# A change to a kernel

A Trainium2 kernel in raw Bass. Each change is traced through the code before it is run; then its result is given, and at the end why.

## The inputs

The reference program's inputs, by name, type and shape:

~~~text
x: float32 [128, 64, 128]
ctx_1024: float32 [128, 64, 128]
mask_1x1xSxS2_ik0: int32 [1, 1, 64, 64]
L0_attn_Wq: float32 [128, 128]
L0_attn_Wk: float32 [128, 128]
L0_attn_Wv: float32 [128, 128]
L0_attn_Wo: float32 [128, 128]
L0_xattn_Wq: float32 [128, 128]
L0_xattn_bq: float32 [128]
L0_xattn_Wk: float32 [128, 128]
L0_xattn_bk: float32 [128]
L0_xattn_Wv: float32 [128, 128]
L0_xattn_bv: float32 [128]
L0_xattn_Wo: float32 [128, 128]
L0_xattn_bo: float32 [128]
L0_ffn_gate_W: float32 [8, 128]
L0_ffn_gate_b: float32 [8]
L0_ffn_wi_W: float32 [512, 128]
L0_ffn_wi_b: float32 [512]
L0_ffn_wo_W: float32 [128, 512]
L0_ffn_wo_b: float32 [128]
L0_ffn_lora_A: float32 [8, 4, 128]
L0_ffn_lora_B: float32 [8, 512, 4]
L1_attn_Wq: float32 [128, 128]
L1_attn_bq: float32 [128]
L1_attn_Wk: float32 [128, 32]
L1_attn_bk: float32 [32]
L1_attn_Wv: float32 [128, 32]
L1_attn_bv: float32 [32]
L1_attn_Wc: float32 [32, 64]
L1_attn_We: float32 [64, 32]
L1_attn_Wo: float32 [128, 128]
L1_attn_bo: float32 [128]
L1_attn_gamma: float32 [128]
L1_attn_beta: float32 [128]
L1_xattn_Wq: float32 [128, 128]
L1_xattn_Wkv: float32 [256, 128]
L1_xattn_Wout: float32 [128, 128]
L1_xattn_lna_g: float32 [128]
L1_xattn_lna_b: float32 [128]
L1_xattn_lnb_g: float32 [8]
L1_xattn_lnb_b: float32 [8]
L1_xattn_Wqh: float32 [8, 8]
L1_xattn_bqh: float32 [8]
L1_xattn_Wkh: float32 [8, 8]
L1_xattn_bkh: float32 [8]
L1_xattn_Wvh: float32 [8, 8]
L1_xattn_bvh: float32 [8]
L1_xattn_theta: float32 []
L1_xattn_threshold: float32 []
L1_xattn_factor: float32 []
L1_xattn_temp: float32 []
L1_ffn_cn_w1: float32 [128, 128]
L1_ffn_cn_b1: float32 [128]
L1_ffn_cn_w2: float32 [128, 64]
L1_ffn_cn_b2: float32 [64]
L1_ffn_cn_w3: float32 [64, 32]
L1_ffn_cn_b3: float32 [32]
L1_ffn_cn_w4: float32 [32, 1]
L1_ffn_cn_b4: float32 [1]
L1_ffn_gc_w1: float32 [128, 64]
L1_ffn_gc_b1: float32 [64]
L1_ffn_gc_w2: float32 [64, 32]
L1_ffn_gc_b2: float32 [32]
L1_ffn_gc_w3: float32 [32, 1]
L1_ffn_gc_b3: float32 [1]
L1_ffn_adaptive_range: float32 [1]
L2_attn_m1_in_w: float32 [512, 128]
L2_attn_m1_conv_w: float32 [256, 4]
L2_attn_m1_conv_b: float32 [256]
L2_attn_m1_xproj_w: float32 [40, 256]
L2_attn_m1_dt_w: float32 [256, 8]
L2_attn_m1_dt_b: float32 [256]
L2_attn_m1_Alog: float32 [256, 16]
L2_attn_m1_D: float32 [256]
L2_attn_m1_out_w: float32 [128, 256]
L2_attn_m2_in_w: float32 [512, 128]
L2_attn_m2_conv_w: float32 [256, 4]
L2_attn_m2_conv_b: float32 [256]
L2_attn_m2_xproj_w: float32 [40, 256]
L2_attn_m2_dt_w: float32 [256, 8]
L2_attn_m2_dt_b: float32 [256]
L2_attn_m2_Alog: float32 [256, 16]
L2_attn_m2_D: float32 [256]
L2_attn_m2_out_w: float32 [128, 256]
L2_attn_norm_g: float32 [128]
L2_attn_norm_b: float32 [128]
L2_attn_ffn_g: float32 [128]
L2_attn_ffn_b: float32 [128]
L2_attn_ff1_w: float32 [512, 128]
L2_attn_ff1_b: float32 [512]
L2_attn_ff2_w: float32 [128, 512]
L2_attn_ff2_b: float32 [128]
L2_xattn_Wq: float32 [128, 512]
L2_xattn_Wk: float32 [128, 512]
L2_xattn_Wv: float32 [128, 512]
L2_xattn_Wo: float32 [512, 128]
L2_xattn_bo: float32 [128]
L2_ffn_w_router: float32 [128]
L2_ffn_W_qkv: float32 [384, 128]
L2_ffn_W_out: float32 [128, 128]
L2_ffn_g1: float32 [128]
L2_ffn_g2: float32 [128]
L2_ffn_W1: float32 [341, 128]
L2_ffn_W2: float32 [341, 128]
L2_ffn_W3: float32 [128, 341]
L3_attn_W_qkv: float32 [128, 4096]
L3_attn_W_out: float32 [2048, 128]
L3_xattn_wq_w: float32 [128, 128]
L3_xattn_wq_b: float32 [128]
L3_xattn_wk_w: float32 [128, 128]
L3_xattn_wk_b: float32 [128]
L3_xattn_wv_w: float32 [128, 128]
L3_xattn_wv_b: float32 [128]
L3_xattn_out_w: float32 [128, 128]
L3_xattn_out_b: float32 [128]
L3_ffn_router_w: float32 [128, 8]
L3_ffn_w1: float32 [8, 128, 256]
L3_ffn_w2: float32 [8, 256, 128]
~~~

## The kernel

This version passes the check below. Parts that the changes do not touch are left out, as marked.

~~~python
import math
from contextlib import ExitStack
import numpy as np
import concourse.bass as bass
from concourse import mybir
from concourse.alu_op_type import AluOpType as ALU
F32 = mybir.dt.float32
BF16 = mybir.dt.bfloat16
I32 = mybir.dt.int32
ACT = mybir.ActivationFunctionType
AX = mybir.AxisListType.X
P = 128
D = 128
S = 64
TPG = 4
GT = TPG * P
# ... lines 17 to 20 left out
        def sb(name, shape, dt=F32):
            return ctx.enter_context(nc.sbuf_tensor(name, shape, dt))
        self.nc, self.NG, self.NT = nc, groups, groups * TPG
        pad = self.NT + 2 * TPG
        self.X = sb("X", [P, pad, D])
        self.Y = sb("Y", [P, pad, D])
# ... lines 27 to 32 left out
        self.ident = sb("ident", [P, P])
# ... lines 34 to 42 left out
    def sb(self, name, shape, dt=F32):
        return self.ctx.enter_context(self.nc.sbuf_tensor(f"{self.name}_{name}", shape, dt))
    def ps(self, name, shape):
        return self.ctx.enter_context(self.nc.psum_tensor(f"{self.name}_{name}", shape, F32))
    def sem(self, name):
        self.sems.append(self.nc.alloc_semaphore(name=f"{self.name}_{name}"))
        return self.sems[-1]
def bc(ap, shape):
    return ap.to_broadcast(shape)
# ... lines 52 to 90 left out
    def __init__(self, C, sc, eps, second=None):
        self.C, self.eps, self.second = C, eps, second
        self.shifted, self.rooted = sc.sem("shifted_var"), sc.sem("rooted_var")
    def dve(self, dve):
        C, nc = self.C, self.C.nc
# ... lines 96 to 120 left out
        self.C, self.eps, self.mean_square = C, eps, mean_square
        self.shifted, self.rooted = sc.sem("shifted_var"), sc.sem("rooted_var")
    def dve(self, dve):
        C, nc = self.C, self.C.nc
# ... lines 125 to 142 left out
NH, HD = 16, 8
# ... lines 144 to 148 left out
def attn16_table(C, name, mode, W, kT_dram=None):
    nc = C.nc
    rope, mask, rank = mode == "rope", mode == "mask", mode == "rank"
    cross = mode in ("ctx", "mask")
    UC = UT * P
# ... lines 154 to 157 left out
        sb, ps, sem = sc.sb, sc.ps, sc.sem
# ... lines 159 to 175 left out
        xn, xnT = sb("xn", [P, UT, D]), sb("xnT", [P, 2, UC])
# ... lines 177 to 204 left out
        out_done, out_read, scaled, begun = sem("out_done"), sem("out_read"), sem("scaled"), sem("begun")
# ... lines 206 to 693 left out
def attn16_linear(C, name, W):
    nc = C.nc
    UC = UT * P
# ... lines 697 to 701 left out
        sb, ps, sem = sc.sb, sc.ps, sc.sem
# ... lines 703 to 706 left out
        both, bv32w = sb("both", [32, D]), sb("bv32w", [32, P])
        wk, wv, bk, bv = sb("wk", [P, D]), sb("wv", [P, D]), sb("bk", [P, 1]), sb("bv", [P, D])
        xn, xnT = sb("xn", [P, 2, UT, D]), sb("xnT", [P, 2, UC])
# ... lines 710 to 727 left out
        out_done, out_read, scaled, begun = sem("out_done"), sem("out_read"), sem("scaled"), sem("begun")
# ... lines 729 to 991 left out
        self.C, self.nc, self.bank, self.src, self.scale, self.shift = C, C.nc, bank, src, scale, shift
        self.xn, self.xnT = sc.sb("xn", [P, TPG, D]), sc.sb("xnT", [P, GT])
# ... lines 994 to 1021 left out
def rows(t, i):
    return t[:, bass.ds(i * TPG, TPG), :]
PAIR = 2 * TPG
# ... lines 1025 to 1031 left out
        loaded, begun = sc.sem("loaded"), sc.sem("begun")
# ... lines 1033 to 1076 left out
def gated_ffn(C, name, W):
# ... lines 1078 to 1080 left out
    NF = len(chunks)
    with ExitStack() as ctx:
        sc = Scope(nc, ctx, name)
        sb, ps, sem = sc.sb, sc.ps, sc.sem
# ... lines 1085 to 1088 left out
        ps_j, ps_o = ps("ps_j", [P, GT]), ps("ps_o", [P, GT])
# ... lines 1090 to 1153 left out
NE = 8
# ... lines 1155 to 1166 left out
def lora_ffn(C, name, W):
    nc = C.nc
    F = W["wi"].shape[1]
    NF = F // P
    R = W["B"].shape[0] // NF
# ... lines 1172 to 1174 left out
        sb, ps, sem = sc.sb, sc.ps, sc.sem
        wi, wo, ga, lb = sb("wi", [P, F]), sb("wo", [P, NF, D]), sb("ga", [P, NE + R]), sb("lb", [P, P])
        gb, wib, wob, falling = sb("gb", [P, NE]), sb("wib", [P, NF]), sb("wob", [P, D]), sb("falling", [P, NE])
        xn, xnT = sb("xn", [P, TPG, D]), sb("xnT", [P, 2, GT])
        logits, onehot = sb("logits", [P, TPG, NE]), sb("onehot", [P, TPG, NE])
        best, place = sb("best", [P, TPG]), sb("place", [P, TPG])
        low, lowT = sb("low", [P, TPG, NF, R]), sb("lowT", [P, GT])
        hid = sb("hid", [P, NF, GT])
        st, mv = sb("st", [P, TPG, 6]), sb("mv", [P, TPG, 2])
        ps_j, ps_o = ps("ps_j", [P, GT]), ps("ps_o", [P, GT])
# ... lines 1185 to 1190 left out
        begun = sem("begun")
# ... lines 1192 to 1275 left out
            def front(j):
                for p in range(TPG):
                    n = j * TPG + p
                    last = nc.vector.tensor_scalar(xn[:, p, :], C.X[:, n, :], C.RS[:, bass.ds(n, 1)],
                                                   C.NM[:, bass.ds(n, 1)], ALU.mult, ALU.add)
                last.then_inc(xn_ready, 1)
# ... lines 1282 to 1306 left out
def topk_ffn(C, name, W):
    nc = C.nc
    F = W["w1"].shape[2]
    NF = F // P
    with ExitStack() as ctx:
        sc = Scope(nc, ctx, name)
        sb, ps, sem = sc.sb, sc.ps, sc.sem
        w1, w2, wr = sb("w1", [P, NE, F]), sb("w2", [P, NE, NF, D]), sb("wr", [P, NE])
        falling = sb("falling", [P, NE])
        prob, rest = sb("prob", [P, TPG, NE]), sb("rest", [P, TPG, NE])
# ... lines 1317 to 1322 left out
        ps_j = ps("ps_j", [P, GT])
# ... lines 1324 to 1433 left out
def attn64(C, name, W, groups_of_heads, q_per_kv, kT_dram=None):
# ... lines 1435 to 1443 left out
    START = [("q", n, 0) for n in range(NJ)] + [("k", n, 0) for n in range(NK)] + [("v", n, 0) for n in range(NV)]
    START += [("q", n, 1) for n in range(2)]
    HALF0 = len(START) // 2
    MID = PER // 2
    PAIRS_ = 2 * HG
    NX = 2 * PAIRS_
    with ExitStack() as ctx:
        sc = Scope(nc, ctx, name)
        sb, ps, sem = sc.sb, sc.ps, sc.sem
# ... lines 1453 to 1457 left out
        xn, xnT = sb("xn", [P, TPG, D]), sb("xnT", [P, 2, GT])
# ... lines 1459 to 1465 left out
        ps_out, ps_j = ps("ps_out", [P, TPG, D]), ps("ps_j", [P, GT])
        spare = [ps_j[:], ps_o[:, 0, :], ps_o[:, 1, :], ps_t[:, 0, :], ps_t[:, 1, :]]
        bank = [ps_j[:]] + [ps_o[:, n, :] for n in range(MID - 1)] + [ps_j[:]] + [ps_t[:, n, :] for n in range(MID - 1)]
# ... lines 1469 to 1475 left out
        out_done, out_read, begun, scaled_rows = sem("out_done"), sem("out_read"), sem("begun"), sem("scaled_rows")
# ... lines 1477 to 1515 left out
            def hold():
                pe.sem_inc(begun, 1)
            def project(kind, n, g, hg, par, gpar, to):
                if kind == "q":
                    last = nc.tensor.matmul(to, wq[:, hg * NJ + n, :], xnT[:, gpar, :], start=True, stop=True)
                elif kind == "k":
                    last = nc.tensor.matmul(to, wk[:, hg * NK + n, :], kvb[:, gpar, :], start=True, stop=True)
                else:
                    for q in range(VSEQ):
                        for half in range(2):
                            last = nc.tensor.matmul(
                                to[HW * half:HW * half + HW, q * NK * HW:(q + 1) * NK * HW],
                                kvb[:, gpar, (n * VSEQ + q) * S:(n * VSEQ + q + 1) * S],
                                wv[:, half, hg * NK * HW:(hg + 1) * NK * HW], start=True, stop=True)
                last.then_inc(proj_done, 1)
# ... lines 1531 to 1660 left out
        def take_chunk(eng, copy, scaled, x, s, k):
            kind, n, ahead = chunks(s)[k]
            eng.wait_ge(proj_done, chunk_count(x, k))
            take(eng, copy, scaled, kind, n, (s // 2 + ahead) % 2, bank[k]).then_inc(taken[k % 2], 1)
        def take_start(eng, copy, scaled, odd):
            for n in range(odd, len(START), 2):
                kind, m, pp = START[n]
# ... lines 1668 to 1738 left out
        def _(dve):
# ... lines 1740 to 1744 left out
            def shift(x, s):
                out = s1[:, s % 2, :, :, :]
                raw = ps_s[:].rearrange("p a (t j k) -> p t a j k", t=UT, k=S)
                halves = out.rearrange("p t (j a) k -> p t a j k", a=2)
# ... lines 1749 to 1806 left out
def coupled_ffn(C, name, W):
    nc = C.nc
    NSET, NPAIR = 4, C.NG // 2
    PT, PC = 2 * TPG, 2 * GT
# ... lines 1811 to 1814 left out
    with ExitStack() as ctx:
        sc = Scope(nc, ctx, name)
        sb, ps, sem = sc.sb, sc.ps, sc.sem
# ... lines 1818 to 1821 left out
        perm, reach, pick = sb("perm", [P, P]), sb("reach", [P, 1]), sb("pick", [P, 2])
# ... lines 1823 to 1825 left out
        xn = sb("xn", [P, 2, PT, D])
# ... lines 1827 to 1829 left out
        bank = ps("bank", [P, NSET, 2, GT])
# ... lines 1831 to 1844 left out
        first = [j // NSET * STEPS + OFFSET[j % NSET] for j in range(NPAIR)]
# ... lines 1846 to 1852 left out
        def _(sp):
            for to, of in loads:
                sp.dma_start(to, of).then_inc(loaded, 16)
        @block.tensor
        def _(pe):
# ... lines 1858 to 1865 left out
            def global_layer(n, to, w, of):
                pe.wait_ge(g_act, n)
                nc.tensor.matmul(to, w, of, start=True, stop=True).then_inc(g_done, 1)
# ... lines 1869 to 1936 left out
        def _(act):
# ... lines 1938 to 1940 left out
            def enter(q, r):
                act.wait_ge(xT_done[q], r + 1)
                nc.scalar.activation(cur[:, q, :], bank[:, q, :, :].rearrange("p e n -> p (e n)"), ACT.Copy).then_inc(cur_ready[q], 1)
            def layer(q, done, l):
                act.wait_ge(l_done[q], done + 1)
                both = bank[:, q, :, :].rearrange("p e n -> p (e n)")
# ... lines 1947 to 1956 left out
            nc.scalar.activation(mean[:], bank[:, NSET - 1, 0, 0:NSEQ], ACT.Copy).then_inc(g_act, 1)
            for t in slots:
# ... lines 1959 to 1964 left out
                if t == 0:
                    act.wait_ge(g_done, 2)
                    nc.scalar.activation(gh0[:], bank[0:S, NSET - 1, 1, 0:NSEQ], ACT.Gelu, bias=gb0[:, 0:1]).then_inc(g_act, 1)
                if t == 1:
                    act.wait_ge(g_done, 3)
                    nc.scalar.activation(gh1[:], bank[0:32, NSET - 1, 0, 0:NSEQ], ACT.Gelu, bias=gb1[:, 0:1]).then_inc(g_act, 1)
                if t == 2:
                    act.wait_ge(g_done, 4)
                    nc.scalar.activation(gain[:], bank[:, NSET - 1, 1, 0:NSEQ], ACT.Tanh, scale=0.5, bias=gb2[:, 0:1]).then_inc(g_act, 1)
        @block.gpsimd
        def _(pool):
            pool.wait_ge(prepared, 1)
            for j in range(NPAIR):
                at = slice(j * PT, (j + 1) * PT)
# ... lines 1979 to 1985 left out
        def _(dve):
# ... lines 1987 to 2010 left out
            def leave(j, q, r):
                dve.wait_ge(back_done[q], r + 1)
                to = C.X[:, j * PT:(j + 1) * PT, :]
                tensor(to, bank[:, q, :, :].rearrange("p e (t d) -> p (e t) d", d=D), to, ALU.add).then_inc(back_read[q], 1)
# ... lines 2015 to 2031 left out
                    ts(gain[:], gain[:], reach7[:, 0:1], 0.1, ALU.mult, ALU.add)
                    dve.drain()
# ... lines 2034 to 2065 stand in the diff
        ps_j, ps_k = ps("ps_j", [P, GT]), ps("ps_k", [P, GT])
        bank = (ps_j, ps_k)
# ... lines 2068 to 2080 stand in the diff
        block = ctx.enter_context(nc.Block())
        loads = [(g, "g"), (be, "be"), (in_w, "in_w"), (taps, "taps"), (conv_b, "conv_b"), (xp, "xp"),
                 (dt_b, "dt_b"), (A, "A"), (Dp, "D"), (out_w, "out_w"), (pick_row, "pick_row")]
# ... lines 2084 to 2087 left out
        both = [P, NHF, GT]
        @block.sync
        def _(sp):
# ... lines 2091 to 2113 stand in the diff
            nc.gpsimd.memset(hT[:], 0.0).then_inc(prepared, 1)
            nc.gpsimd.memset(dBx[:], 0.0).then_inc(dBx_ready, FREE_STATES)
            pool.drain()
            def hold():
                pool.sem_inc(begun, 1)
            def multiply(to, one, other):
                return nc.gpsimd.tensor_tensor(to, one, other, ALU.mult)
            def state(j, s, par, in_prologue=False):
                slot = s // CHUNK % SLOTS
                if s % CHUNK == 0:
                    pool.wait_ge(B_loaded[slot], j * 32 + (s // FREE_STATES * 16 + 16))
# ... lines 2125 to 2132 stand in the diff
                    hold()
                    nc.gpsimd.tensor_tensor(dt[:, par, :, :], x[:], ln[:], ALU.add)
                elif s == 12:
                    pool.wait_ge(excess, j + 1)
                    hold()
                    nc.gpsimd.tensor_tensor(v[:], v[:], e[:], ALU.add)
                    pool.drain()
                elif s == 13:
                    multiply(v[:], v[:], r[:])
                    pool.drain()
                elif s == 14:
# ... lines 2144 to 2150 stand in the diff
            for s in range(AHEAD):
                state(0, s, 0, True)
            with pool.Fori(0, C.NG // 2) as pair:
# ... lines 2154 to 2159 stand in the diff
                        state(i + 1, s, 1 - par)
        @block.tensor
        def _(pe):
            pe.wait_ge(loaded, n_loaded)
            pe.wait_ge(prepared, n_prepared)
            def turn(j):
                pe.wait_ge(xn_ready, j + 1)
                for p in range(TPG):
                    to = ps_j[:, p * P:(p + 1) * P]
                    if first:
                        last = nc.tensor.transpose(to, xn[:, p, :], C.ident[:])
# ... lines 2171 to 2179 stand in the diff
                if step == 1:
                    last.then_inc(xs_done, 1)
            def gate(j, m):
                pe.wait_ge(x_ready, j + 1)
                nc.tensor.matmul(bank[m][:], in_w[:, DI + m * P:DI + (m + 1) * P], hT[:, :, NTAP - 1:], start=True,
                                 stop=True).then_inc(z_done, 1)
# ... lines 2186 to 2220 stand in the diff
                elif s == 7:
# ... lines 2222 to 2262 stand in the diff
        def _(act):
            if first:
                scales.act(act)
            act.wait_ge(loaded, n_loaded)
            nc.scalar.activation(A[:], A[:], ACT.Exp).then_inc(a_ready, 1)
            act.wait_ge(prepared, n_prepared)
            seqs = lambda t: t.rearrange("p (s n) -> p s n", n=S)[:, :, 1:]
            def exponentials():
                nc.scalar.preload_act_table_set("natural_log_exp_and_others")
# ... lines 2272 to 2287 left out
            def state(j, s, par):
                for m in range(NHF):
                    h = 2 * s + m
                    back = 3 if h >= 2 else 2
# ... lines 2292 to 2358 stand in the diff
                    for s in range(AHEAD, NS):
                        state(i, s, par)
# ... lines 2361 to 2368 stand in the diff
        def _(dve):
            if first:
                scales.dve(dve)
            nc.vector.memset(mark[:, 0:1], 0.0).then_inc(scaled, 1)
            dve.wait_ge(loaded, n_loaded)
            for k in range(NTAP):
# ... lines 2375 to 2414 stand in the diff
                    weigh(0, s - 1, False)
            with dve.Fori(0, C.NG // 2) as pair:
                for par in range(2):
                    i = pair * 2 + par
# ... lines 2419 to 2425 stand in the diff
                    dve.wait_ge(y_added, i * NS + NS)
                    nc.vector.tensor_tensor(q[:], sz[:, par, :, :], ps_y[:], ALU.mult).then_inc(y_ready, 1)
                    weigh(i + 1, 0)
                    scan(i + 1, 2)
                    weigh(i + 1, 1)
# ... lines 2431 to 2437 stand in the diff
    nc = C.nc
    with ExitStack() as ctx:
        sc = Scope(nc, ctx, name)
        xn, t = sc.sb("xn", [P, 2, PAIR, D]), sc.sb("t", [P, 2, PAIR, D])
# ... lines 2442 to 2469 left out
def gelu_ffn(C, name, W):
    nc = C.nc
    F = W["w1"].shape[1]
    NF = F // P
    with ExitStack() as ctx:
        sc = Scope(nc, ctx, name)
        sb, ps, sem = sc.sb, sc.ps, sc.sem
# ... lines 2477 to 2480 left out
        ps_j, ps_o, ps_h = ps("ps_j", [P, GT]), ps("ps_o", [P, GT]), ps("ps_h", [P, NF, GT])
# ... lines 2482 to 2490 left out
        def _(sp):
            for to, of in loads:
                sp.dma_start(to, of).then_inc(loaded, 16)
# ... lines 2494 to 2540 left out
FT = 16
# ... lines 2542 to 2548 left out
def focus_block(C, name, ctx_rows, W):
    nc = C.nc
    with ExitStack() as ctx:
        sc = Scope(nc, ctx, name)
        sb, ps, sem = sc.sb, sc.ps, sc.sem
# ... lines 2554 to 2601 left out
        sums_in, summed, y_ready, y_done, y_read, x_ready = (
            sem(n) for n in ("sums_in", "summed", "y_ready", "y_done", "y_read", "x_ready"))
        begun = sem("begun")
# ... lines 2605 to 2624 left out
        def _(sp):
            for r in range(4):
                for b in range(2):
                    at = (2 * r + b) * FT
                    sp.dma_start(xr[at:at + FT, :, :], C.X[S * b:S * b + FT, r:C.NT:4, :]).then_inc(rows_in[0], 16)
# ... lines 2630 to 2635 left out
            for r in range(4):
                for b in range(2):
                    at = (2 * r + b) * FT
# ... lines 2639 to 2642 left out
        def _(pe):
# ... lines 2644 to 2678 left out
            def project(ph, n):
                j, it, ch = job(ph, n)
                if it:
                    pe.wait_ge(cur_added, before(ph, n - ph["chunks"] + 1))
                    pe.wait_ge(kv_taken, j - ph["chunks"] + 1)
                elif ph["first"]:
                    pe.wait_ge(e_cur, 16 + ch * 2 + 2)
                    pe.wait_ge(e_vals, 8 + ch + 1)
                else:
                    pe.wait_ge(e_cur, 2 * ch + 2)
                    pe.wait_ge(e_vals, ch + 1)
                nc.tensor.matmul(ps_a[:, 0, :], centred_q[:], cur[ch], start=True, stop=True)
                nc.tensor.matmul(ps_a[:, 1, :], centred_k[:], keys[ch], start=True, stop=True).then_inc(qk_done, 1)
# ... lines 2692 to 2711 left out
            def scores(ph, n):
                j, _, _ = job(ph, n)
                pe.wait_ge(qk_ready, j + 1)
                for t in range(4):
                    for g in range(4):
                        pair = 4 * t + g
# ... lines 2718 to 2743 left out
            def weigh(ph, n):
                j, _, _ = job(ph, n)
                pe.wait_ge(pT_ready, 4 * j + 4)
                for t in range(4):
                    for g in range(4):
                        q = slice(t * P + 32 * g, t * P + 32 * g + 32)
                        for r in range(RG):
                            rr = slice(32 * r, 32 * r + 32)
                            nc.tensor.matmul(ps_a[rr, 0, q], vbd[:, 4 * t + g, r, :, :].rearrange("p h d -> p (h d)"), pT[:, r, q], start=True, stop=True,
                                             skip_group_check=True)
                for r in range(RG):
                    rr = slice(32 * r, 32 * r + 32)
                    last = nc.tensor.matmul(ps_a[rr, 1, :], vmask[:, 0:32], pT[:, r, :], start=True, stop=True)
                last.then_inc(out_done, 1)
# ... lines 2758 to 3038 left out
        def _(dve):
# ... lines 3040 to 3127 left out
            def shift(ph, n):
# ... lines 3129 to 3135 left out
                tt(wide(s1[:, j % 2, :, :]), wide(ps_s[:]), bc(mx[:].unsqueeze(3), [P, RG, 4 * HR, 32]),
                   ALU.subtract).then_inc(scores_read, 1)
# ... lines 3138 to 3228 left out
            for c in range(FCHUNKS):
                chosen(c, 0).then_inc(y_ready, 1)
# ... lines 3231 to 3252 left out
def constants():
# ... lines 3254 to 3277 left out
    bias = np.where(rel <= 0, slopes.astype(np.float32)[:, None, None] * rel, np.float32(-BIG))
    bias = bias.reshape(4, 2, 2, 2, S, S).transpose(0, 2, 1, 3, 4, 5).reshape(32, S, S)
    c["table_a3"] = twice(bias).reshape(P, 4, UH, S)
    perm = np.zeros((P, P), np.float32)
    quarter = np.arange(D // 4)
    for to, of, sign in ((0, 2, 1), (1, 3, -1), (2, 0, -1), (3, 1, 1)):
# ... lines 3284 to 3292 stand in the diff
    base = (200.0 * (10.0 ** (mel / 2595.0) - 1.0) / 1000.0).astype(np.float32)
    c["base"] = base[np.arange(P) % HD // 2].reshape(P, 1)
    head = np.kron(np.eye(NH), np.ones((HD, HD)))
# ... lines 3296 to 3307 left out
def layouts(v):
# ... lines 3309 to 3370 left out
    halves = lambda x: np.ascontiguousarray(x.reshape(NHF, P, -1).transpose(1, 0, 2))
    for d in ("m1", "m2"):
        m = lambda n: v[f"L2_attn_{d}_{n}"]
        a[d + "_in_w"] = np.ascontiguousarray(m("in_w").T)
        a[d + "_taps"] = np.ascontiguousarray(np.broadcast_to(m("conv_w").T[None], (P, NTAP, DI)))
# ... lines 3376 to 3384 stand in the diff
    a["m3_b1"], a["m3_b2"] = np.ascontiguousarray(v["L2_attn_ff1_b"].reshape(-1, P).T), row("L2_attn_ff2_b")
    a["m3_g"], a["m3_be"] = col("L2_attn_ffn_g"), col("L2_attn_ffn_b")
# ... lines 3387 to 3405 left out
def pick(A, prefix, /, **names):
    return {k: A[n if n in A else prefix + n][:] for k, n in names.items()}
def blocks(C, A):
# ... lines 3409 to 3429 left out
    def l1_ffn():
        names = [f"{k}{n}" for k, m in (("w", 4), ("b", 4), ("gw", 3), ("gb", 3)) for n in range(m)]
        coupled_ffn(C, "f1", pick(A, "f1_", perm="perm", reach="reach", pick="pick_mean", **{n: n for n in names}))
# ... lines 3433 to 3440 stand in the diff
        attn64(C, "c2", pick(A, "c2_", wq="wq", wk="wk", wv="wv", wo="wo", bo="bo"), 1, 1, A["ctxT"])
    def l3_attn():
# ... lines 3443 to 3449 left out
        C = Core(nc, ctx, groups)
# ... lines 3451 to 3455 left out
def kernel(**inputs):
# ... lines 3457 to 3461 left out
    A = {k[3:]: nc.dram_tensor(k, a.shape, mybir.dt.from_np(a.dtype), kind="ExternalInput").ap() for k, a in arrays.items()}
# ... lines 3463 to 3467 left out
~~~

## The check

Each version is built for the chip and then run in the instruction-level simulator with its race detector on. The run must end, and the outputs must be finite and agree with the reference within bounds. A version can fail by a data race, a semaphore race, a deadlock, NaN or inf, wrong values, a read of memory that it has not written, or a refusal by the build. The simulator fills memory that was never written with NaN and refuses most reads of bytes that still belong to an earlier tile. The race detector takes semaphore waits and drains, with what follows from them, as order. Queue order serves between TensorE's matmuls and transposes, except in the row-tile case below; on another engine it does not order a compute instruction's write after an earlier compute instruction's read, whatever the distance. It also counts as data races, when nothing orders them, two engines on one PSUM bank and 32-partition quadrant, reads included; two matmuls from different row tiles of one tiling mode into one bank and quadrant; and two Pool instructions in which different Q7 cores both read or both write the same 16 partitions, the cores being counted from each operand's start partition. A wait on an engine's compute instruction covers its earlier compute instructions. Most reads of SBUF or PSUM bytes last written under another tensor's name are refused, padding included.

## Change 1, to the kernel above

~~~diff
--- before.py
+++ after.py
@@ -2034,32 +2034,37 @@
 DI, NS, NTAP, DTR = 256, 16, 4, 8
 NHF = DI // P
 PADW = S + NTAP - 1
-def mamba(C, name, W, first, B_rows):
+def mamba(C, name, W, first, BC_rows, part_rows):
     nc = C.nc
     AHEAD = 3
     SLOTS, CHUNK, BX, HS = 4, 2, 4, 4
+    POOL_WEIGHS = (4, 9)
+    DVE_WEIGHS = [s for s in range(NS) if s not in POOL_WEIGHS]
+    NDW, NPW = len(DVE_WEIGHS), len(POOL_WEIGHS)
+    SKIPPED, SPLIT, PIECE = 6, 8, NS * GT // P
     FREE_HALVES, FREE_STATES, FREE_ROWS = 3, SLOTS * CHUNK, 1
     with ExitStack() as ctx:
         sc = Scope(nc, ctx, name)
         sb, ps, sem = sc.sb, sc.ps, sc.sem
         g, be = sb("g", [P, 1]), sb("be", [P, 1])
         in_w, taps = sb("in_w", [P, 2 * DI]), sb("taps", [P, NTAP, DI])
-        conv_b, xp = sb("conv_b", [P, NHF]), sb("xp", [P, NHF, P])
+        conv_b, xp = sb("conv_b", [P, NHF]), sb("xp", [P, NHF, 64])
         dt_w, dt_b = sb("dt_w", [P, DI]), sb("dt_b", [P, NHF])
         A, Dp = sb("A", [P, NHF, NS]), sb("Dp", [P, NHF])
         diagD, out_w = sb("diagD", [P, NHF, P]), sb("out_w", [P, NHF, D])
-        pick_row = sb("pick_row", [P, 2 * NS])
+        pick_row = sb("pick_row", [P, NS])
         sel = sb("sel", [P, NS, P], BF16)
         flip = sb("flip", [P, P])
-        xn, mark = sb("xn", [P, TPG, D]), sb("mark", [P, 4])
+        xn, mark = sb("xn", [P, TPG, D]), sb("mark", [P, 5])
         hT = sb("hT", [P, SPG, PADW])
         xs, sz = sb("xs", [P, 2, NHF, GT]), sb("sz", [P, 2, NHF, GT])
         low = sb("low", [P, GT])
         parts = sb("parts", [P, 2, GT], BF16)
+        piece, rest, split = sb("piece", [P, PIECE]), sb("rest", [P, PIECE]), sb("split", [P, 3, PIECE], BF16)
         x, e, r, v, ln = (sb(n, [P, NHF, GT]) for n in ("x", "e", "r", "v", "ln"))
         q = e
-        dt, dtx = sb("dt", [P, 2, NHF, GT]), sb("dtx", [P, 2, NHF, GT])
-        Bs = sb("Bs", [P, SLOTS, CHUNK, GT])
+        dt, dtx = sb("dt", [P, 2, NHF, GT]), sb("dtx", [P, NHF, GT])
+        Bs, Cs = sb("Bs", [P, SLOTS, CHUNK, GT]), sb("Cs", [P, NPW, GT])
         dBx = sb("dBx", [P, BX, NHF, GT])
         hs, yc = sb("hs", [P, HS, NHF, GT]), sb("yc", [P, 2, NHF, GT])
         ps_dA, ps_C, ps_y = ps("ps_dA", [P, 3, GT]), ps("ps_C", [P, GT]), ps("ps_y", [P, NHF, GT])
@@ -2068,13 +2073,15 @@
         loaded, prepared, a_ready = sem("loaded"), sem("prepared"), sem("a_ready")
         xn_ready, xT_done, hT_ready = sem("xn_ready"), sem("xT_done"), sem("hT_ready")
         xs_done, z_done, xs_ready, z_ready = sem("xs_done"), sem("z_done"), sem("xs_ready"), sem("z_ready")
-        dbl_done, high_ready, parts_ready = sem("dbl_done"), sem("high_ready"), sem("parts_ready")
+        dbl_done, piece_loaded, split_ready = sem("dbl_done"), sem("piece_loaded"), sem("split_ready")
+        split_stored, parts_loaded, Cs_loaded = sem("split_stored"), sem("parts_loaded"), sem("Cs_loaded")
         dt_done, x_ready, excess, Y_ready = sem("dt_done"), sem("x_ready"), sem("excess"), sem("Y_ready")
         ln_ready = sem("ln_ready")
         dt_ready = sem("dt_ready")
-        B_low, B_stored, dBx_ready, C_done = sem("B_low"), sem("B_stored"), sem("dBx_ready"), sem("C_done")
+        rows_low, rows_stored, dBx_ready, C_done = sem("rows_low"), sem("rows_stored"), sem("dBx_ready"), sem("C_done")
         B_loaded = [sem(f"B_loaded{n}") for n in range(SLOTS)]
         decay, scanned, yc_ready, y_added = sem("decay"), sem("scanned"), sem("yc_ready"), sem("y_added")
+        hs_weighed = sem("hs_weighed")
         y_ready, out_done, out_read = sem("y_ready"), sem("out_done"), sem("out_read")
         begun, scaled = sem("begun"), sem("scaled")
         scales = NormScales(C, sc, 1e-5, 1e-5) if first else None
@@ -2091,23 +2098,39 @@
             for to, k in loads:
                 sp.dma_start(to[:], W[k]).then_inc(loaded, 16)
             sp.dma_start(dt_w[rank_rows, :], W["dt_w"]).then_inc(loaded, 16)
-            def store_B(j, par):
-                sp.wait_ge(B_low, j + 1)
-                sp.dma_start(B_rows[par], low[0:NS, :]).then_inc(B_stored, 16)
-                sp.wait_ge(B_stored, j * 16 + 16)
+            def store_rows(j, par):
+                sp.wait_ge(rows_low, j + 1)
+                sp.dma_start(BC_rows[par], low[0:2 * NS, :]).then_inc(rows_stored, 16)
+                sp.wait_ge(rows_stored, j * 16 + 16)
                 sp.sem_inc(begun, 1)
+                sp.dma_start(piece[:], BC_rows[par, NS:2 * NS, :].rearrange("s (q t) -> (s q) t", t=PIECE)).then_inc(piece_loaded, 16)
+            def load_parts(j, par):
+                sp.wait_ge(split_ready, j + 1)
+                sp.dma_start(part_rows[par].rearrange("k (p t) -> p k t", t=PIECE), split[:]).then_inc(split_stored, 16)
+                sp.wait_ge(split_stored, j * 16 + 16)
+                sp.sem_inc(begun, 1)
+                sp.dma_start(parts[0:3 * NS, par, :], part_rows[par].rearrange("k (s t) -> (k s) t", t=GT)).then_inc(parts_loaded, 16)
             def spread_B(j, par, c):
                 sp.wait_ge(dBx_ready, j * NS + CHUNK * c + CHUNK)
-                rows_ = B_rows[par, CHUNK * c:CHUNK * c + CHUNK, :]
+                rows_ = BC_rows[par, CHUNK * c:CHUNK * c + CHUNK, :]
                 sp.dma_start(Bs[:, c % SLOTS, :, :], bc(rows_.unsqueeze(0), [P, CHUNK, GT])).then_inc(B_loaded[c % SLOTS], 16)
+            def spread_Cs(j, par):
+                sp.wait_ge(hs_weighed, j * NPW + NPW)
+                for k, s in enumerate(POOL_WEIGHS):
+                    sp.dma_start(Cs[:, k, :], bc(BC_rows[par, NS + s:NS + s + 1, :], [P, GT])).then_inc(Cs_loaded, 16)
             with sp.Fori(0, C.NG // 2) as pair:
                 for par in range(2):
-                    store_B(pair * 2 + par, par)
+                    store_rows(pair * 2 + par, par)
                     for c in range(NS // CHUNK):
+                        if c == 2:
+                            load_parts(pair * 2 + par, par)
+                        if c == 3:
+                            spread_Cs(pair * 2 + par, par)
                         spread_B(pair * 2 + par, par, c)
-            store_B(C.NG, 0)
+            store_rows(C.NG, 0)
             for c in range((AHEAD + CHUNK - 1) // CHUNK):
                 spread_B(C.NG, 0, c)
+            load_parts(C.NG, 0)
         n_prepared = 2
         @block.gpsimd
         def _(pool):
@@ -2125,8 +2148,14 @@
                 if s >= BX or not in_prologue:
                     pool.wait_ge(scanned, j * (2 * NS) + (2 * s - 2 * BX + 2 + FREE_HALVES))
                 hold()
-                multiply(dBx[:, s % BX, :, :], dtx[:, par, :, :],
+                multiply(dBx[:, s % BX, :, :], dtx[:],
                          bc(Bs[:, slot, s % CHUNK, :].unsqueeze(1), both)).then_inc(dBx_ready, 1)
+            def weigh(j, s):
+                k = POOL_WEIGHS.index(s)
+                pool.wait_ge(scanned, j * (2 * NS) + (2 * s + NHF + FREE_HALVES))
+                pool.wait_ge(Cs_loaded, j * (16 * NPW) + 16 * NPW)
+                hold()
+                multiply(hs[:, s % HS, :, :], hs[:, s % HS, :, :], bc(Cs[:, k, :].unsqueeze(1), both)).then_inc(hs_weighed, 1)
             def front(j, s, par):
                 if s == 11:
                     pool.wait_ge(ln_ready, j + 1)
@@ -2144,7 +2173,8 @@
                     nc.gpsimd.tensor_tensor(dt[:, par, :, :], dt[:, par, :, :], v[:], ALU.add).then_inc(dt_ready, 1)
                     pool.drain()
                 elif s == 15:
-                    multiply(dtx[:, par, :, :], dt[:, par, :, :], xs[:, par, :, :])
+                    pool.drain()
+                    multiply(dtx[:], dt[:, par, :, :], xs[:, par, :, :])
                     pool.drain()
             for s in range(11, 16):
                 front(0, s, 0)
@@ -2154,6 +2184,8 @@
                 for par in range(2):
                     i = pair * 2 + par
                     for s in range(AHEAD, NS):
+                        if s - BX in POOL_WEIGHS:
+                            weigh(i, s - BX)
                         state(i, s, par)
                         front(i + 1, s, 1 - par)
                     for s in range(AHEAD):
@@ -2171,9 +2203,11 @@
                     else:
                         last = nc.tensor.matmul(to, xn[:, p, :], flip[:], start=True, stop=True)
                 last.then_inc(xT_done, 1)
-            def convolve(j, m, step):
+            def convolve(j, m, step, behind=True):
                 if m == 0 and step == 0:
                     pe.wait_ge(hT_ready, j + 1)
+                if m == 1 and step == 0 and behind:
+                    pe.wait_ge(z_ready, j * NHF)
                 for k in (2 * step, 2 * step + 1):
                     last = nc.tensor.matmul(bank[m][:], taps[:, k, m * P:(m + 1) * P], hT[:, :, k:k + S],
                                             start=k == 0, stop=k == NTAP - 1)
@@ -2186,35 +2220,53 @@
             def low_products(j, par):
                 pe.wait_ge(xs_ready, j * NHF + 2)
                 for m in range(NHF):
-                    last = nc.tensor.matmul(ps_j[:], xp[:, m, :], xs[:, par, m, :], start=m == 0, stop=m == NHF - 1)
+                    last = nc.tensor.matmul(ps_k[0:64, :], xp[:, m, :], xs[:, par, m, :], start=m == 0, stop=m == NHF - 1)
                 last.then_inc(dbl_done, 1)
             def step_sizes(j, in_loop):
-                pe.wait_ge(parts_ready, j + 1)
+                pe.wait_ge(rows_low, j + 1)
                 if in_loop:
                     pe.wait_ge(out_read, j)
                 for m in range(NHF):
                     last = nc.tensor.matmul(bank[m][:], dt_w[rank_rows, m * P:(m + 1) * P], low[rank_rows, :], start=True,
                                             stop=True)
                 last.then_inc(dt_done, 1)
-            def spread_C(s, par):
-                nc.tensor.matmul(ps_C[:], sel[:, s, :], parts[:, par, :], start=True, stop=True).then_inc(C_done, 1)
+            def spread_C(j, s, par):
+                if s == 0:
+                    pe.wait_ge(parts_loaded, j * 16 + 16)
+                nc.tensor.matmul(ps_C[:], sel[0:3 * NS, s, :], parts[0:3 * NS, par, :], start=True, stop=True).then_inc(C_done, 1)
             def skip(par):
                 for m in range(NHF):
                     nc.tensor.matmul(ps_y[:, m, :], diagD[:, m, :], xs[:, par, m, :], start=False, stop=False)
             def project(i):
                 pe.wait_ge(y_ready, i + 2)
-                pe.wait_ge(xs_ready, i * NHF + 6)
+                pe.wait_ge(xs_ready, i * NHF + 5)
                 for p in range(TPG):
                     for m in range(NHF):
-                        last = nc.tensor.matmul(ps_k[:, p * D:(p + 1) * D], q[:, m, p * P:(p + 1) * P], out_w[:, m, :],
+                        last = nc.tensor.matmul(ps_j[:, p * D:(p + 1) * D], q[:, m, p * P:(p + 1) * P], out_w[:, m, :],
                                                 start=m == 0, stop=m == NHF - 1)
                 last.then_inc(out_done, 1)
-            def add_state(s):
+            def add(of, s):
                 for m in range(NHF):
-                    last = nc.tensor.matmul(ps_y[:, m, :], C.ident[:], yc[:, s % 2, m, :], start=s == 0, stop=s == NS - 1)
+                    last = nc.tensor.matmul(ps_y[:, m, :], C.ident[:], of[:, m, :], start=s == 0, stop=s == NS - 1)
                 last.then_inc(y_added, 1)
+            def step(j, s, par, between=None):
+                if s in POOL_WEIGHS:
+                    pe.wait_ge(hs_weighed, j * NPW + (POOL_WEIGHS.index(s) + 1 + NPW))
+                    add(hs[:, s % HS, :, :], s)
+                    return
+                rank = DVE_WEIGHS.index(s)
+                pe.wait_ge(yc_ready, j * NDW + (rank + 1 + FREE_ROWS))
+                if rank + 1 < NDW:
+                    spread_C(j, DVE_WEIGHS[rank + 1], par)
+                else:
+                    spread_C(j + 1, 0, 1 - par)
+                if between is not None:
+                    between()
+                add(yc[:, rank % 2, :, :], s)
             def front(j, s, par, in_loop):
-                if s == 1:
+                if s == 0:
+                    convolve(j, 1, 1)
+                elif s == 2:
                     low_products(j, par)
                 elif s == 4:
                     step_sizes(j, in_loop)
@@ -2222,41 +2274,31 @@
                     gate(j, 0)
                     gate(j, 1)
                 elif s == 10:
-                    pe.wait_ge(z_ready, j * NHF + 2)
+                    pe.wait_ge(z_ready, j * NHF + 1)
                     turn(j + 1)
-                elif 11 <= s < 15:
-                    convolve(j + 1, (s - 11) // 2, (s - 11) % 2)
+                elif 12 <= s < 15:
+                    convolve(j + 1, (s - 12) // 2, (s - 12) % 2)
             turn(0)
             for m in range(NHF):
-                for step in range(2):
-                    convolve(0, m, step)
-            for s in range(NS):
+                for half in range(2):
+                    convolve(0, m, half, False)
+            for s in range(1, NS):
                 front(0, s, 0, False)
-            spread_C(0, 0)
+            spread_C(0, 0, 0)
             for s in range(AHEAD):
                 front(1, s, 1, False)
-                pe.wait_ge(yc_ready, s + 1 + FREE_ROWS)
-                spread_C(s + 1, 0)
-                add_state(s)
+                step(0, s, 0)
             with pe.Fori(0, C.NG // 2) as pair:
                 for par in range(2):
                     i = pair * 2 + par
                     for s in range(AHEAD, NS):
-                        to = (s + 1) % NS
-                        its = par if to == s + 1 else 1 - par
                         front(i + 1, s, 1 - par, True)
-                        if s == 6:
+                        if s == SKIPPED:
                             skip(par)
-                        pe.wait_ge(yc_ready, i * NS + (s + 1 + FREE_ROWS))
-                        spread_C(to, its)
-                        add_state(s)
+                        step(i, s, par)
                     for s in range(AHEAD):
                         front(i + 2, s, par, True)
-                        pe.wait_ge(yc_ready, i * NS + (NS + s + 1 + FREE_ROWS))
-                        spread_C(s + 1, 1 - par)
-                        if s == 0:
-                            project(i)
-                        add_state(s)
+                        step(i + 1, s, 1 - par, (lambda: project(i)) if s == 0 else None)
             for m in range(NHF):
                 nc.tensor.matmul(ps_y[:, m, :], C.ident[:], yc[:, (AHEAD - 1) % 2, m, :], start=False, stop=True)
         @block.scalar
@@ -2292,67 +2334,72 @@
                     act.wait_ge(scanned, j * (2 * NS) + (h - back + 1 + FREE_HALVES))
                     nc.scalar.activation(seqs(ps_dA[:, h % 3, :]), seqs(dt[:, par, m, :]), ACT.Exp,
                                          scale=A[:, m, s:s + 1]).then_inc(decay, 1)
-            def activate(j, par, in_loop):
-                if in_loop:
-                    act.wait_ge(y_added, j * NS - 2 * NS + 7)
-                for m in range(NHF):
-                    act.wait_ge(xs_done, j * NHF + m + 1)
-                    nc.scalar.activation(xs[:, par, m, :], bank[m][:], ACT.Silu,
-                                         bias=conv_b[:, m:m + 1]).then_inc(xs_ready, 1)
+            def activate(j, m, par, in_loop):
+                if m == 0 and in_loop:
+                    act.wait_ge(y_added, j * NS - 2 * NS + (SKIPPED + 1))
+                act.wait_ge(xs_done, j * NHF + m + 1)
+                nc.scalar.activation(xs[:, par, m, :], bank[m][:], ACT.Silu, bias=conv_b[:, m:m + 1]).then_inc(xs_ready, 1)
+                exponentials()
+            def gate(j, m, par, in_loop):
+                if m == 0 and in_loop:
+                    act.wait_ge(y_ready, j)
+                act.wait_ge(z_done, j * NHF + m + 1)
+                nc.scalar.activation(sz[:, par, m, :], bank[m][:], ACT.Silu).then_inc(z_ready, 1)
+                exponentials()
             def front(j, s, par, in_loop):
-                if s == 3:
-                    act.wait_ge(dbl_done, j + 1)
-                    if in_loop:
-                        act.wait_ge(B_stored, j * 16)
-                    nc.scalar.activation(low[0:64, :], ps_j[0:64, :], ACT.Copy).then_inc(B_low, 1)
-                    nc.scalar.activation(parts[:, par, :], ps_j[:], ACT.Copy).then_inc(high_ready, 1)
+                if s == 0:
+                    activate(j, 0, par, in_loop)
+                elif s == 3:
+                    activate(j, 1, par, in_loop)
                 elif s == 4 and in_loop:
                     act.wait_ge(xT_done, j + 1)
                     normalise(j + 1)
-                elif s == 6:
+                elif s == 5:
+                    act.wait_ge(dbl_done, j + 1)
+                    if in_loop:
+                        act.wait_ge(rows_stored, j * 16)
+                    nc.scalar.activation(low[0:64, :], ps_k[0:64, :], ACT.Copy).then_inc(rows_low, 1)
+                elif s == 7:
                     act.wait_ge(dt_done, j + 1)
                     for m in range(NHF):
                         nc.scalar.activation(e[:, m, :], bank[m][:], ACT.Abs, bias=dt_b[:, m:m + 1])
-                elif s == 7:
+                elif s == 8:
                     act.drain()
                     for m in range(NHF):
                         last = nc.scalar.activation(x[:, m, :], bank[m][:], ACT.Relu, bias=dt_b[:, m:m + 1])
                     last.then_inc(x_ready, 1)
                     nc.scalar.activation(e[:], e[:], ACT.Exp, scale=-1.0)
-                elif s == 8:
+                elif s == 9:
                     act.drain()
                     nc.scalar.activation(v[:], e[:], ACT.Identity, bias=1.0)
                     act.drain()
                     nc.scalar.activation(ln[:], v[:], ACT.Ln).then_inc(ln_ready, 1)
                 elif s == 10:
-                    if in_loop:
-                        act.wait_ge(y_ready, j)
-                    for m in range(NHF):
-                        act.wait_ge(z_done, j * NHF + m + 1)
-                        nc.scalar.activation(sz[:, par, m, :], bank[m][:], ACT.Silu).then_inc(z_ready, 1)
-                    exponentials()
-                elif s == 9:
                     act.drain()
                     nc.scalar.activation(v[:], v[:], ACT.Identity, scale=-1.0, bias=1.0)
                     nc.scalar.activation(r[:], ln[:], ACT.Exp, scale=-1.0).then_inc(excess, 1)
-                elif s == 12:
+                elif s == 11:
+                    gate(j, 0, par, in_loop)
+                elif s == 13:
                     copy_rows(j + 1)
-                elif s == 14 and first and in_loop:
+                elif s == 14:
+                    gate(j, 1, par, in_loop)
+                elif s == 15 and first and in_loop:
                     first_norm(j - 1)
             act.wait_ge(scaled, 1)
             normalise(0)
             act.wait_ge(xT_done, 1)
             normalise(1)
             copy_rows(0)
-            activate(0, 0, False)
-            exponentials()
-            for s in range(AHEAD, NS):
+            activate(0, 0, 0, False)
+            activate(0, 1, 0, False)
+            for s in range(AHEAD + 1, NS):
                 front(0, s, 0, False)
             act.wait_ge(dt_ready, 1)
-            for s in range(AHEAD):
+            state(0, 0, 0)
+            front(1, 0, 1, False)
+            for s in range(1, AHEAD):
                 state(0, s, 0)
-            activate(1, 1, False)
-            exponentials()
             with act.Fori(0, C.NG // 2) as pair:
                 for par in range(2):
                     i = pair * 2 + par
@@ -2361,8 +2408,7 @@
                         front(i + 1, s, 1 - par, True)
                     act.wait_ge(dt_ready, i + 2)
                     state(i + 1, 0, 1 - par)
-                    activate(i + 2, par, True)
-                    exponentials()
+                    front(i + 2, 0, par, True)
                     for s in range(1, AHEAD):
                         state(i + 1, s, 1 - par)
         @block.vector
@@ -2375,40 +2421,50 @@
                 nc.vector.tensor_tensor(taps[:, k, :], taps[:, k, :], in_w[:, 0:DI], ALU.mult)
             for m in range(NHF):
                 nc.vector.tensor_scalar(diagD[:, m, :], C.ident[:], Dp[:, m:m + 1], None, ALU.mult)
-            nc.vector.tensor_copy(sel[:], bc(pick_row[:, NS:].unsqueeze(2), [P, NS, P]))
+            nc.vector.tensor_copy(sel[:], bc(pick_row[:].unsqueeze(2), [P, NS, P]))
             nc.vector.memset(mark[:, 1:2], 0.0).then_inc(out_read, 1)
             nc.vector.memset(mark[:, 2:3], 0.0).then_inc(y_ready, 1)
             nc.vector.memset(ps_dA[:], 0.0).then_inc(scanned, FREE_HALVES)
             nc.vector.memset(mark[:, 3:4], 0.0).then_inc(yc_ready, FREE_ROWS)
+            nc.vector.memset(mark[:, 4:5], 0.0).then_inc(hs_weighed, NPW)
             dve.wait_ge(a_ready, 1)
             nc.vector.tensor_scalar(A[:], A[:], -1.0, None, ALU.mult).then_inc(prepared, 1)
             dve.drain()
-            def front(j, s, par):
-                if s == 3:
-                    dve.wait_ge(high_ready, j + 1)
-                    nc.vector.tensor_tensor(low[64:128, :], ps_j[64:128, :], parts[64:128, par, :], ALU.subtract)
-                    dve.drain()
-                    nc.vector.tensor_copy(parts[64:128, par, :], low[64:128, :])
-                    dve.drain()
-                    nc.vector.tensor_tensor(low[96:128, :], low[96:128, :], parts[96:128, par, :], ALU.subtract)
-                    dve.drain()
-                    nc.vector.tensor_copy(parts[96:128, par, :], low[96:128, :]).then_inc(parts_ready, 1)
+            def split_rows(j):
+                dve.wait_ge(piece_loaded, j * 16 + 16)
+                nc.vector.tensor_copy(split[:, 0, :], piece[:])
+                dve.drain()
+                nc.vector.tensor_tensor(rest[:], piece[:], split[:, 0, :], ALU.subtract)
+                dve.drain()
+                nc.vector.tensor_copy(split[:, 1, :], rest[:])
+                dve.drain()
+                nc.vector.tensor_tensor(rest[:], rest[:], split[:, 1, :], ALU.subtract)
+                dve.drain()
+                nc.vector.tensor_copy(split[:, 2, :], rest[:]).then_inc(split_ready, 1)
             def scan(j, s, in_prologue=False):
                 if s >= HS or not in_prologue:
-                    dve.wait_ge(yc_ready, j * NS + (s - HS + 1 + FREE_ROWS))
+                    weighed = (s - HS) % NS
+                    back = 1 if s < HS else 0
+                    if weighed in POOL_WEIGHS:
+                        dve.wait_ge(y_added, j * NS + (weighed + 1 - back * NS))
+                    else:
+                        dve.wait_ge(yc_ready, j * NDW + (DVE_WEIGHS.index(weighed) + 1 - back * NDW + FREE_ROWS))
                 dve.wait_ge(dBx_ready, j * NS + (s + 1 + FREE_STATES))
                 for m in range(NHF):
                     dve.wait_ge(decay, j * (2 * NS) + (2 * s + m + 1))
                     nc.vector.tensor_tensor_scan(hs[:, s % HS, m, :], ps_dA[:, (2 * s + m) % 3, :], dBx[:, s % BX, m, :], 0.0,
                                                  ALU.mult, ALU.add).then_inc(scanned, 1)
             def weigh(j, s, wait_free=True):
+                if s in POOL_WEIGHS:
+                    return
+                rank = DVE_WEIGHS.index(s)
                 dve.wait_ge(scanned, j * (2 * NS) + (2 * s + NHF + FREE_HALVES))
                 if wait_free:
-                    dve.wait_ge(y_added, j * NS + (s - 1))
-                dve.wait_ge(C_done, j * NS + (s + 1))
-                nc.vector.tensor_tensor(yc[:, s % 2, :, :], hs[:, s % HS, :, :], bc(ps_C[:].unsqueeze(1), both),
+                    dve.wait_ge(y_added, j * NS + (DVE_WEIGHS[rank - 2] + 1 - (NS if rank < 2 else 0)))
+                dve.wait_ge(C_done, j * NDW + (rank + 1))
+                nc.vector.tensor_tensor(yc[:, rank % 2, :, :], hs[:, s % HS, :, :], bc(ps_C[:].unsqueeze(1), both),
                                         ALU.mult).then_inc(yc_ready, 1)
-            front(0, 3, 0)
+            split_rows(0)
             for s in range(AHEAD):
                 scan(0, s, True)
                 if s:
@@ -2419,7 +2475,8 @@
                     for s in range(AHEAD, NS):
                         scan(i, s)
                         weigh(i, s - 1)
-                        front(i + 1, s, 1 - par)
+                        if s == SPLIT:
+                            split_rows(i + 1)
                     scan(i + 1, 0)
                     weigh(i, NS - 1)
                     scan(i + 1, 1)
@@ -2431,7 +2488,7 @@
                     dve.wait_ge(out_done, i + 1)
                     if first:
                         dve.wait_ge(Y_ready, i + 1)
-                    nc.vector.tensor_tensor(rows(C.Y, i), ps_k[:].rearrange("p (t d) -> p t d", d=D), rows(C.Y, i),
+                    nc.vector.tensor_tensor(rows(C.Y, i), ps_j[:].rearrange("p (t d) -> p t d", d=D), rows(C.Y, i),
                                             ALU.add).then_inc(out_read, 1)
             weigh(C.NG, AHEAD - 1)
 def mamba_join(C, name):
@@ -3284,9 +3341,9 @@
         perm[of * 32 + quarter, to * 32 + quarter] = sign
     c["perm"] = perm
     c["pick_mean"] = (row[:, None] // S == np.arange(2)[None, :]).astype(np.float32) / S
-    pick_row = np.zeros((P, 2 * NS), np.float32)
-    for part in (0, 64, 96):
-        pick_row[part + np.arange(2 * NS), np.arange(2 * NS)] = 1
+    pick_row = np.zeros((P, NS), np.float32)
+    for part in range(3):
+        pick_row[part * NS + np.arange(NS), np.arange(NS)] = 1
     c["pick_row"] = pick_row
     c["flip"] = np.kron(np.eye(2, dtype=np.float32), np.eye(S, dtype=np.float32)[::-1]).astype(np.float32)
     mel = np.linspace(0.0, 2595.0 * np.log10(1.0 + 4000.0 / 200.0), PAIRS)
@@ -3376,9 +3433,8 @@
         a[d + "_conv_b"], a[d + "_dt_b"], a[d + "_D"] = (halves(m(n))[:, :, 0].copy() for n in ("conv_b", "dt_b", "D"))
         low = np.zeros((DI, P), np.float32)
         low[:, 32:32 + DTR] = m("xproj_w")[:DTR].T
-        for at in (0, 64, 96):
-            low[:, at:at + 2 * NS] = m("xproj_w")[DTR:].T
-        a[d + "_xp"], a[d + "_out_w"] = halves(low), halves(m("out_w").T)
+        low[:, 0:2 * NS] = m("xproj_w")[DTR:].T
+        a[d + "_xp"], a[d + "_out_w"] = halves(low[:, :64]), halves(m("out_w").T)
         a[d + "_dt_w"], a[d + "_A"] = np.ascontiguousarray(m("dt_w").T), halves(m("Alog"))
         a[d + "_g"], a[d + "_be"] = col("L2_attn_norm_g"), col("L2_attn_norm_b")
     a["m3_w1"], a["m3_w2"] = t("L2_attn_ff1_w"), t("L2_attn_ff2_w")
@@ -3433,8 +3489,9 @@
     def l2_attn():
         names = ("in_w", "taps", "conv_b", "xp", "dt_w", "dt_b", "A", "D", "out_w", "pick_row", "flip", "g", "be")
         for d in ("m1", "m2"):
-            B_rows = C.nc.dram_tensor(d + "_B_rows", (2, NS, GT), F32, kind="Internal").ap()
-            mamba(C, d, pick(A, d + "_", **{n: n for n in names}), d == "m1", B_rows)
+            BC_rows = C.nc.dram_tensor(d + "_BC_rows", (2, 2 * NS, GT), F32, kind="Internal").ap()
+            part_rows = C.nc.dram_tensor(d + "_part_rows", (2, 3, NS * GT), BF16, kind="Internal").ap()
+            mamba(C, d, pick(A, d + "_", **{n: n for n in names}), d == "m1", BC_rows, part_rows)
         mamba_join(C, "mj")
         gelu_ffn(C, "m3", pick(A, "m3_", w1="w1", w2="w2", b1="b1", b2="b2", g="g", be="be"))
     def l2_xattn():
~~~

### Trace

1. The hunks, in order.
   - Constants: POOL_WEIGHS=(4,9), so DVE_WEIGHS has 14 entries and NPW=2. SKIPPED=6, SPLIT=8, PIECE=16*512/128=64.
   - Buffers: `xp` is [P,2,64], `pick_row` [P,16], `mark` 5 columns. New: `piece`, `rest`, `split`, `Cs`. `dtx` loses its parity.
   - Semaphores: `piece_loaded`, `split_ready`, `split_stored`, `parts_loaded`, `Cs_loaded`, `hs_weighed`. `high_ready` and `parts_ready` go.
   - SP: B and C rows go to DRAM; C comes back as `piece`, as three bf16 parts, and as two broadcast rows.
   - Pool: `weigh` multiplies hs in place; there is a drain before dtx.
   - PE: `low_products` goes to ps_k[0:64], `project` to ps_j. Convolution steps are shifted, and `spread_C` reads 48 rows.
   - ACT: `activate` and `gate` are split per half, and the stages are shifted.
   - DVE: `split_rows`, new scan/weigh counts, output read from ps_j.
   - Host: `pick_row`, `xp`, DRAM tensors.

2. Shapes. `BC_rows[par, 16:32, :]` as "(s q) t" with t=64 gives 16*8=128 rows, fitting `piece`. `part_rows[par]` is (3,8192). "p k t" gives [128,3,64], fitting `split`, and "(k s) t" with t=512 gives [48,512], fitting `parts[0:3*NS, par, :]`. Flat position p*64+t equals s*512+column. `pick_row[part*NS+n, n]=1` selects the three parts of state n. The host puts B and C in columns 0:32 and dt in 32:40, and `halves(low[:, :64])` gives [P,2,64]. `Cs` reads row NS+s, which is C's row s. The values are right.

3. Bank ps_j. Does `project(i)` overwrite unread data? PE issues the first-half convolution of tile i+2 at s=12,13. ACT reads it in `activate(i+2,0)`, raising `xs_ready` to 2(i+2)+1=2i+5, exactly what `project` awaits. The next ps_j write is `step_sizes(i+2)`, waiting `out_read` i+2. With the initial 1, that is the DVE read of tile i. Then `gate` waits `x_ready`, `turn` waits `z_ready` 2j+1, and the next convolution waits `hT_ready`. Each reader is awaited.

4. Bank ps_k. `convolve(j+1,1,0)` at s=14 waits `z_ready` (j+1)*2, both gates of j. Its second step runs at the next s=0. `low_products` waits `xs_ready` 2j+2, so the second activate has read ps_k. `step_sizes` waits `rows_low`, so the copy has read it. It also comes from another row tile (row 32), and the same wait separates it from the earlier matmuls. The PSUM total stays 3+1+2+2=8 banks.

5. hT. ACT formerly awaited both z_done counts before `copy_rows`; now only the first is awaited by s=13. Can `gate(j,1)` still read hT? `turn(j+1)` comes after it on PE, where matmuls complete in order, and `copy_rows(j+1)` consumes the result of that turn. The body of `copy_rows` is left out. The caller at s=13 does not wait for that transpose, so the wait belongs inside; the printed lines show no fault.

6. q shares e. ACT writes e at s=7 after `dt_done`, which is behind `project` on PE. Pool reads e at s=12 of front(i+1). DVE writes q only after scan(i+1,0), whose dBx follows that Pool work. sz half 1: PE's wait on z_ready (j+1)*2 precedes the y_added counts that DVE awaits, so the read is ordered.

7. Counts. Tile j has 14 yc increments, 14 C_done and 2 hs_weighed. `scan(0,8)` reuses hs slot 0 of state 4 and waits y_added 5; `scan(0,13)` waits y_added 10. `scan(1,0)` has weighed=12, rank 10, giving yc_ready 14+11-14+1=12, which is state 12 of tile 0. `weigh(1,0)` waits y_added 16+15-16=15, state 14, the last user of yc[0]; `weigh(1,1)` waits 16, state 15. Fourteen is even, so rank parity carries over. After `step(0,3)`, `spread_C` for state 5 goes out; state 4 needs none. After state 15 comes the next tile's state 0. ps_C is rewritten only after the matching yc_ready. The closing matmul takes yc[0], rank 2.

8. hs in place. Pool waits scanned j*32+2s+5, both halves of state s plus the initial 3. PE waits hs_weighed j*2+index+3, and DVE's next write of the slot waits for PE's read. The initial increment of 2 comes before any scan on DVE, so Pool's increments cannot precede it.

9. DMA reuse. `piece` is reloaded after `load_parts(j-1)` waited for `split_ready`. `split` is rewritten at tile i, s=8, after DVE's `weigh(i,0)` waited C_done, which follows PE's parts_loaded, which follows split_stored. `parts[par]` is reloaded after split_ready, whose DVE had passed all C_done of the tile two back. The two Cs DMAs share a semaphore, but Pool waits for the full 32 per tile and the next pair waits hs_weighed j*2+2. BC_rows of j-2 has been consumed by Pool and DVE before rows_low j+1. The skill's DMA page makes the full 16 the sign of landing, and both DRAM write/read pairs have that wait.

10. dtx single. In Pool's loop state(i,15) comes before front(i+1,15), whose added `pool.drain()` ends its reads. A second drain stands between the write and state(i+1,0). `split_rows` drains between each dependent pair. Its last read of `rest` is ordered before the next call through split_ready, SP and piece_loaded.

11. Deadlock, middle of tile i.
   - PE s=4 waits ACT s=5, whose state(i,5) needs scan (4,0); that needs slot 0 free.
   - PE step 4 waits Pool's weigh before state 8, needing scan 4 and Cs. SP loads Cs after hs_weighed of tile i-1.
   - Pool has supplied dBx 0 to 7 by then.
   - PE s=7 waits ACT s=8, needing scan (7,0), slot 3 free.
   - PE step 9 waits Pool's weigh at its s=13, after ln_ready and excess from ACT s=9,10. ACT state 10 needs scan (9,0), which does not need step 9.
   - PE s=10 waits ACT s=11, needing scan (10,0).
   - PE s=12 waits ACT s=13, needing scan (12,0), whose slot was last used by state 8, weighed by DVE. PE s=14 needs scan (13,0), requiring y_added 10, already given.

12. Deadlock, edges. PE front(i+2,2) waits for activate half 1, which ACT does after state 3 of the next tile, needing scan (2,0). DVE reaches that scan after weigh(i+1,0), with C_done from step 15. In the prologue, low_products(1) similarly needs state(0,3), with scan (2,0) done. SP's load_parts(0) needs split_rows(0), which DVE runs first. At the end split_rows(NG) runs at s=8, and `load_parts(C.NG, 0)` serves the last spread_C. split_rows(i+1) needs store_rows(i+1), behind spread_B(i,7), which needs only Pool state 7. No cycle appears.

13. Legality and space. K=48 and M=64 start at partition 0. Pool touches only SBUF. SBUF growth is about 0.3 KiB: Cs adds 4096 bytes, dtx drops 4096. The total cannot be formed from these lines.

14. The riskiest new access is the in-place hs multiply with PE reading it. It is closed by `pe.wait_ge(hs_weighed, ...)` and by the y_added wait in `scan`. The next riskiest, project on ps_j, is closed by xs_ready i*NHF+5 and out_read. Remaining doubt lies in the unseen `copy_rows` and the SBUF total. The forecast is that the version passes.

Verdict before the run: it passes the check (chance of passing: 80 in 100).

### Result

The version deadlocked.

~~~text
DeadlockException: Deadlock detected!
simulate(): machine quiescent with 13 timeline(s) still parked — deadlock:
  The program has branches, so an instruction said to be still to come may never run.
  Core 0: PE is stuck at I-17904 (Matmult, kernel.py:2223): m1_xs_ready (Sem108) is 35 and must be >= 36. Everything found on this core that adds to it has run; ACT I-18592 (Activation, kernel.py:2341) is the last in program order.
  Core 0: PL is stuck at I-19390 (EventSemaphore, just before kernel.py:41): barrier_Pool_Activation_PE_DVE_SP_gather (Sem96) is 3 and must be >= 4. PE I-19383 (Drain, just after kernel.py:2303) would add 1, but comes 11 instructions after I-17904, where PE is stuck; 84 more instructions would add to it.
  Core 0: DVE is stuck at I-19386 (EventSemaphore, just after kernel.py:2465): barrier_Pool_Activation_PE_DVE_SP_release (Sem97) is 0 and must be >= 1. PL I-19391 (EventSemaphore, just before kernel.py:41) would add 4, but comes 1 instruction after I-19390, where PL is stuck; 21 more instructions would add to it.
  Core 0: ACT is stuck at I-19382 (EventSemaphore): barrier_Pool_Activation_PE_DVE_SP_release (Sem97) is 0 and must be >= 1. PL I-19391 (EventSemaphore, just before kernel.py:41) would add 4, but comes 1 instruction after I-19390, where PL is stuck; 21 more instructions would add to it.
  ... the rest is left out
~~~

## Trying a fix

PE waits for `m1_xs_ready` 36 and finds 35. `low_products(j, par)` waits for `j * NHF + 2`, so j is 17. DVE, ACT and Pool already stand at the closing barrier, so this is the last pass, i = 15. There PE's `front(i + 2, 2, par, True)` asks for both halves of tile 17. ACT gives half 0 in `front(i + 2, 0, par, True)`, but the change moved half 1 to its stage s == 3, which only a further pass would reach. Each earlier pass was served by its successor. Step 12 relied on that next tile. The message is cut, but its PE line suffices.

ACT can supply the missing `activate` after its loop. PE's loop body as written makes its call for the last tile as for the others, and earlier tiles need it. The other printed prefetches have their tails.

~~~diff
--- before.py
+++ after.py
@@ -2412,4 +2412,5 @@
                     for s in range(1, AHEAD):
                         state(i + 1, s, 1 - par)
+            activate(C.NG + 1, 1, 1, True)
         @block.vector
         def _(dve):
~~~

The added call waits for `xs_done` 36, which PE's `convolve(17, 1, 1)` at s == 0 gives before the stuck matmul. It then raises `xs_ready` to 36. Its write to `xs` is covered by half 0's earlier `y_added` wait, and `low_products` waits for its read of `ps_k`. No buffer or semaphore is added. The remaining risk is a race or wrong value that the deadlock hid, perhaps around the unseen `copy_rows`. Chance of passing: 85 in 100.

The patched version passed the check.

The run confirms the missing increment: with one `activate(C.NG + 1, 1, 1, True)` after ACT's loop, the patched version passes, and no race or wrong value showed behind the deadlock; it was not run on a chip. The patch cures the fault and keeps the split of `activate`. It costs one `activate` for a tile past the end, whose result only `low_products` reads. The tries' numbers hold.

## Why change 1 failed

A wait that asks for more increments than the program contains can never pass. The rule comes from the code and from the counts in the message. Before the change `activate(i + 2, par, True)` stood in ACT's loop body and did both halves at once, which covered PE's read-ahead in the last pass too. A chip would hang as well (not run); the hang page of the Trainium skill names unsatisfiable semaphore waits as a cause.

The trace in hindsight. Step 12 went wrong. It wrote that `front(i+2,2)` "waits for activate half 1, which ACT does after state 3 of the next tile", and then closed with "No cycle appears". It assumed that a next pass always exists, and looked for a cycle where the fault is a missing increment. Its look at the end covered only SP's and DVE's work for tile C.NG.

Putting i = C.NG - 1 into both loops shows the fault. PE takes tile C.NG + 1 through s = 2, while ACT's only `front` call for that tile is `front(i + 2, 0, par, True)`, and `@block.vector` follows with nothing after the loop.

Step 3 did the matching sum, 2i+5, for `project`, whose wait the change lowered from `i * NHF + 6` to `i * NHF + 5`. That sum is right, but the same total was not set against the wait in `low_products`.

To carry over. When a change splits a producer's step across loop trips while a consumer on another engine runs ahead of the loop, put the last trip's index into both and compare the total of increments with the highest count awaited.
